# Expert phase: GpSimd takes over the shared-expert squaring of every batch, and the head-square step is split into two halves

A Trainium2 kernel in raw Bass, reviewed for correctness before it was run.

## The reference

~~~python
import numpy as np
import jax
import jax.numpy as jnp
def _softmax(x, axis=-1):
    return jax.nn.softmax(x, axis=axis)
def _gelu(x):
    return jax.nn.gelu(x, approximate=True)
def _silu(x):
    return jax.nn.silu(x)
def _sigmoid(x):
    return jax.nn.sigmoid(x)
def _layernorm(x, axis=-1, eps=1e-05):
    m = jnp.mean(x, axis=axis, keepdims=True)
    v = jnp.var(x, axis=axis, keepdims=True)
    return (x - m) / jnp.sqrt(v + eps)
def _scatter_add(tgt, idx, src, axis=0):
    return tgt.at[idx].add(src)
def _segment_sum(src, seg, n):
    return jax.ops.segment_sum(src, seg, n)
kernel_name = 'mk_seq_preln_d1_jaxref_r8_6cd500'
def setup_inputs(seed: int=0):
    np.random.seed(seed)
    _w = jnp.asarray
    def _L0_attn_setup():
        import jax, jax.numpy as jnp
        import numpy as np
        import math
        E = 256
        H = 16
        HD = E // H // 2
        DEPTH = 12
        LAMBDA_INIT = 0.8 - 0.6 * math.exp(-0.3 * DEPTH)
        key = jax.random.key(seed)
        ks = jax.random.split(key, 9)
        s = 0.02
        return {'x': jax.random.normal(ks[0], (2, 256, E), jnp.float32), 'Wq': jax.random.normal(ks[1], (E, E), jnp.float32) * s, 'Wk': jax.random.normal(ks[2], (E, E), jnp.float32) * s, 'Wv': jax.random.normal(ks[3], (E, E), jnp.float32) * s, 'Wo': jax.random.normal(ks[4], (E, E), jnp.float32) * s, 'lq1': jax.random.normal(ks[5], (HD,), jnp.float32) * 0.1, 'lk1': jax.random.normal(ks[6], (HD,), jnp.float32) * 0.1, 'lq2': jax.random.normal(ks[7], (HD,), jnp.float32) * 0.1, 'lk2': jax.random.normal(ks[8], (HD,), jnp.float32) * 0.1}
    _L0_attn_in = _L0_attn_setup()
    def _L0_ffn_setup():
        import jax, jax.numpy as jnp
        import numpy as np
        HIDDEN = 256
        MOE_INTER = 128
        SHARED_INTER = 512
        N_EXPERTS = 16
        TOP_K = 2
        N_GROUP = 4
        TOPK_GROUP = 2
        NORM_TOPK_PROB = True
        ROUTED_SCALING = 1.0
        def relu2(x):
            r = jax.nn.relu(x)
            return r * r
        def _get_topk_indices(scores, e_bias):
            T, E = scores.shape
            s = scores + e_bias[None, :]
            gsz = E // N_GROUP
            group_scores = jax.lax.top_k(s.reshape(T, N_GROUP, gsz), 2)[0].sum(-1)
            group_idx = jax.lax.top_k(group_scores, TOPK_GROUP)[1]
            group_mask = jnp.zeros((T, N_GROUP), dtype=bool).at[jnp.arange(T)[:, None], group_idx].set(True)
            score_mask = jnp.repeat(group_mask, gsz, axis=1)
            masked = jnp.where(score_mask, s, 0.0)
            topk_indices = jax.lax.top_k(masked, TOP_K)[1]
            return jax.lax.stop_gradient(topk_indices)
        def _router(x_flat, router_weight, e_bias):
            logits = jnp.einsum('th,eh->te', x_flat.astype(jnp.float32), router_weight.astype(jnp.float32))
            scores = jax.nn.sigmoid(logits)
            topk_indices = _get_topk_indices(scores, e_bias)
            topk_weights = jnp.take_along_axis(scores, topk_indices, axis=1)
            if NORM_TOPK_PROB:
                topk_weights = topk_weights / (topk_weights.sum(-1, keepdims=True) + 1e-20)
            return (topk_indices, topk_weights * ROUTED_SCALING)
        key = jax.random.key(seed)
        ks = jax.random.split(key, 6)
        s = 0.02
        hidden_states = jax.random.normal(ks[0], (1, 256, HIDDEN), dtype=jnp.float32)
        router_weight = jax.random.normal(ks[1], (N_EXPERTS, HIDDEN), dtype=jnp.float32) * s
        e_bias = jnp.zeros((N_EXPERTS,), dtype=jnp.float32)
        w_up = jax.random.normal(ks[2], (N_EXPERTS, HIDDEN, MOE_INTER), dtype=jnp.float32) * s
        w_down = jax.random.normal(ks[3], (N_EXPERTS, MOE_INTER, HIDDEN), dtype=jnp.float32) * s
        shared_up = jax.random.normal(ks[4], (HIDDEN, SHARED_INTER), dtype=jnp.float32) * s
        shared_down = jax.random.normal(ks[5], (SHARED_INTER, HIDDEN), dtype=jnp.float32) * s
        return {'hidden_states': hidden_states, 'router_weight': router_weight, 'e_bias': e_bias, 'w_up': w_up, 'w_down': w_down, 'shared_up': shared_up, 'shared_down': shared_down}
    _L0_ffn_in = _L0_ffn_setup()
    _d = {'L0_attn_x': _L0_attn_in['x'], 'L0_attn_Wq': _L0_attn_in['Wq'], 'L0_attn_Wk': _L0_attn_in['Wk'], 'L0_attn_Wv': _L0_attn_in['Wv'], 'L0_attn_Wo': _L0_attn_in['Wo'], 'L0_attn_lq1': _L0_attn_in['lq1'], 'L0_attn_lk1': _L0_attn_in['lk1'], 'L0_attn_lq2': _L0_attn_in['lq2'], 'L0_attn_lk2': _L0_attn_in['lk2'], 'L0_ffn_router_weight': _L0_ffn_in['router_weight'], 'L0_ffn_e_bias': _L0_ffn_in['e_bias'], 'L0_ffn_w_up': _L0_ffn_in['w_up'], 'L0_ffn_w_down': _L0_ffn_in['w_down'], 'L0_ffn_shared_up': _L0_ffn_in['shared_up'], 'L0_ffn_shared_down': _L0_ffn_in['shared_down']}
    _x0 = _d['L0_attn_x']
    _d['L0_attn_x'] = jax.random.normal(jax.random.fold_in(jax.random.key(seed), 1), (4, 512, 256), dtype=_x0.dtype)
    del _x0
    return _d
def reference(L0_attn_x, L0_attn_Wq, L0_attn_Wk, L0_attn_Wv, L0_attn_Wo, L0_attn_lq1, L0_attn_lk1, L0_attn_lq2, L0_attn_lk2, L0_ffn_router_weight, L0_ffn_e_bias, L0_ffn_w_up, L0_ffn_w_down, L0_ffn_shared_up, L0_ffn_shared_down):
    def _L0_attn_ref(x, Wq, Wk, Wv, Wo, lq1, lk1, lq2, lk2):
        import jax, jax.numpy as jnp
        import numpy as np
        import math
        E = 256
        H = 16
        HD = E // H // 2
        DEPTH = 12
        LAMBDA_INIT = 0.8 - 0.6 * math.exp(-0.3 * DEPTH)
        b, t, e = x.shape
        scaling = HD ** (-0.5)
        q = (x @ Wq).reshape(b, t, 2 * H, HD).transpose(0, 2, 1, 3) * scaling
        k = (x @ Wk).reshape(b, t, 2 * H, HD).transpose(0, 2, 1, 3)
        v = (x @ Wv).reshape(b, t, H, 2 * HD).transpose(0, 2, 1, 3)
        scores = jnp.einsum('bhqd,bhkd->bhqk', q, k)
        causal = jnp.triu(jnp.full((t, t), -jnp.inf, dtype=jnp.float32), 1)
        aw = jax.nn.softmax((scores + causal).astype(jnp.float32), axis=-1)
        lam = jnp.exp(jnp.sum(lq1 * lk1)) - jnp.exp(jnp.sum(lq2 * lk2)) + LAMBDA_INIT
        aw = aw.reshape(b, H, 2, t, t)
        aw = aw[:, :, 0] - lam * aw[:, :, 1]
        attn = jnp.einsum('bhqk,bhkd->bhqd', aw, v)
        attn = attn * jax.lax.rsqrt(jnp.mean(attn * attn, axis=-1, keepdims=True) + 1e-05)
        attn = attn * (1.0 - LAMBDA_INIT)
        attn = attn.transpose(0, 2, 1, 3).reshape(b, t, H * 2 * HD)
        return attn @ Wo
    def _L0_ffn_ref(hidden_states, router_weight, e_bias, w_up, w_down, shared_up, shared_down):
        import jax, jax.numpy as jnp
        import numpy as np
        HIDDEN = 256
        MOE_INTER = 128
        SHARED_INTER = 512
        N_EXPERTS = 16
        TOP_K = 2
        N_GROUP = 4
        TOPK_GROUP = 2
        NORM_TOPK_PROB = True
        ROUTED_SCALING = 1.0
        def relu2(x):
            r = jax.nn.relu(x)
            return r * r
        def _get_topk_indices(scores, e_bias):
            T, E = scores.shape
            s = scores + e_bias[None, :]
            gsz = E // N_GROUP
            group_scores = jax.lax.top_k(s.reshape(T, N_GROUP, gsz), 2)[0].sum(-1)
            group_idx = jax.lax.top_k(group_scores, TOPK_GROUP)[1]
            group_mask = jnp.zeros((T, N_GROUP), dtype=bool).at[jnp.arange(T)[:, None], group_idx].set(True)
            score_mask = jnp.repeat(group_mask, gsz, axis=1)
            masked = jnp.where(score_mask, s, 0.0)
            topk_indices = jax.lax.top_k(masked, TOP_K)[1]
            return jax.lax.stop_gradient(topk_indices)
        def _router(x_flat, router_weight, e_bias):
            logits = jnp.einsum('th,eh->te', x_flat.astype(jnp.float32), router_weight.astype(jnp.float32))
            scores = jax.nn.sigmoid(logits)
            topk_indices = _get_topk_indices(scores, e_bias)
            topk_weights = jnp.take_along_axis(scores, topk_indices, axis=1)
            if NORM_TOPK_PROB:
                topk_weights = topk_weights / (topk_weights.sum(-1, keepdims=True) + 1e-20)
            return (topk_indices, topk_weights * ROUTED_SCALING)
        orig_shape = hidden_states.shape
        x = hidden_states.reshape(-1, HIDDEN)
        T = x.shape[0]
        topk_indices, topk_weights = _router(x, router_weight, e_bias)
        combine = jnp.zeros((T, N_EXPERTS), dtype=topk_weights.dtype).at[jnp.arange(T)[:, None], topk_indices].add(topk_weights)
        h1 = jnp.einsum('th,ehi->tei', x, w_up)
        a = relu2(h1) * combine[:, :, None]
        routed = jnp.einsum('tei,eih->th', a, w_down)
        shared = relu2(hidden_states @ shared_up) @ shared_down
        return routed.reshape(orig_shape) + shared
    x = L0_attn_x
    x = x + _L0_attn_ref(_layernorm(x, axis=-1), L0_attn_Wq, L0_attn_Wk, L0_attn_Wv, L0_attn_Wo, L0_attn_lq1, L0_attn_lk1, L0_attn_lq2, L0_attn_lk2)
    x = x + _L0_ffn_ref(_layernorm(x, axis=-1), L0_ffn_router_weight, L0_ffn_e_bias, L0_ffn_w_up, L0_ffn_w_down, L0_ffn_shared_up, L0_ffn_shared_down)
    return x
_drawn_inputs = setup_inputs
def setup_inputs(seed=0):
    import zlib
    import numpy as np
    out = dict(_drawn_inputs(seed))
    spreads = {'L0_ffn_e_bias': (0.0, 0.332)}
    factors = {'L0_attn_lq1': 8.0,
     'L0_attn_lk1': 8.0,
     'L0_attn_lq2': 7.392,
     'L0_attn_lk2': 6.792,
     'L0_ffn_router_weight': 4.368,
     'L0_ffn_w_up': 3.076,
     'L0_ffn_w_down': 2.812}
    for name, (base, spread) in spreads.items():
        noise = np.random.default_rng([zlib.crc32(name.encode()), seed]).standard_normal(out[name].shape)
        drawn = base * np.exp(spread * noise) if base else spread * noise
        out[name] = jnp.asarray(drawn.astype(out[name].dtype))
    for name, factor in factors.items():
        out[name] = (out[name] * factor).astype(out[name].dtype)
    return out
~~~

## The kernel before

This version passed the check below.

Parts that the change does not touch are left out, as marked.

~~~python
import math
from contextlib import ExitStack
from collections import namedtuple
import concourse.bass as bass
from concourse import mybir
F32 = mybir.dt.float32
F32R = mybir.dt.float32r
BF16 = mybir.dt.bfloat16
ALU = mybir.AluOpType
ACT = mybir.ActivationFunctionType
AX = mybir.AxisListType
P = 128
LAMBDA_INIT = 0.8 - 0.6 * math.exp(-0.3 * 12)
EPS = 1e-5
GROUPS = 4
MASKED = -2.0e38
FAR = -1.0e30
class Shapes:
    pass
class Tensors:
    pass
def named(found):
    return namedtuple("Named", sorted(found))(**found)
def allocator(nc, stack, where, block=""):
    def tensor(name, shape, dt=F32):
        where[name] = stack.enter_context(nc.sbuf_tensor(block + name, list(shape), dt))
    def banks(name, n):
        where[name] = [stack.enter_context(nc.psum_tensor(f"{block}{name}{i}", [P, 512], F32))
                                for i in range(n)]
    def sems(names):
        for name in names.split():
            where[name] = stack.enter_context(nc.semaphore(block + name))
# ... lines 33 to 43 left out
def matmul3(pe, o, w, m, start=True, stop=True):
    pe.matmul(o, w[0], m[1], start=start, stop=False)
    pe.matmul(o, w[1], m[0], start=False, stop=False)
    return pe.matmul(o, w[0], m[0], start=False, stop=stop)
def entries(buf, first, n):
    return buf[:, bass.ds(first, n), :]
def entry(buf, at):
# ... lines 51 to 64 left out
PARTS_STORED = (4 * 2 + 1) * 16
STORED_EARLY = 2
# ... lines 67 to 78 left out
STEP_LOADS = 1 + 4
def project(nc, D, K, S):
    B, T, E, TB, KC, G, HD, VD, VW = D.B, D.T, D.E, D.TB, D.KC, D.G, D.HD, D.VD, D.VW
    made = {}
    with ExitStack() as st:
# ... lines 84 to 102 left out
        w_loaded = [st.enter_context(nc.semaphore(f"w_loaded{n}")) for n in range(4)]
        x_loaded = [st.enter_context(nc.semaphore(f"x_loaded{n}")) for n in range(TB + B - 1)]
# ... lines 105 to 107 left out
        M = named(made)
        LN_STEPS = 2 * TB
        block = st.enter_context(nc.Block())
        @block.sync
        def _(sp):
            for b in range(B):
                for t in range(TB) if b == 0 else (None,):
                    tiles = slice(t, t + 1) if b == 0 else slice(b * TB, (b + 1) * TB)
                    sp.dma_start(M.x[:, tiles], S.x.rearrange("b (t p) e -> p (b t) e", p=P)[:, tiles]
                                 ).then_inc(x_loaded[t if b == 0 else TB - 1 + b], 16)
            def store(b):
                sp.wait_ge(M.ph_ready, 4 * b + 4)
# ... lines 120 to 132 left out
        def _(act):
# ... lines 134 to 137 left out
            def high(n):
                act.wait_ge(w_loaded[n], 16)
                act.copy(M.w_h[:, n] if n < 3 else K.wo_h[:, :, :], M.w_raw[:, n]).then_inc(M.w_high, 1)
            def spread(b):
                act.wait_ge(M.var_ready, b + 1)
# ... lines 143 to 149 left out
            def parts_high(b):
                for c in range(4):
                    act.wait_ge(M.qk_done, 4 * b + c + 1)
                    act.activation(entry(K.part_h, 4 * b + c), M.ps_qk[c][:, :], ACT.Copy,
                                   scale=D.SCALE if c < KC else 1.0).then_inc(M.ph_ready, 1)
            def values(b):
                act.wait_ge(M.v_done, b + 3)
                for t in range(TB):
                    act.copy(K.v_stage[:, bass.ds(b, 1), :, t, :, 0:VD].rearrange("p o g h d -> p (o g) h d"),
                             M.ps_v[t // 2][:, (t % 2) * E:(t % 2 + 1) * E].rearrange(
                                 "p (g h d) -> p g h d", g=G, d=VD)).then_inc(M.v_copied, 1)
            act.activation(M.table[:, :], K.eps_col[:, :], ACT.Sqrt).then_inc(M.table_in, 1)
            for n in range(3):
# ... lines 163 to 180 left out
        def _(pool):
# ... lines 182 to 192 left out
            def low(n):
                high_half = M.w_h[:, n] if n < 3 else K.wo_h[:, :, :]
                low_half = M.w_l[:, n] if n < 3 else K.wo_l[:, :, :]
                pool.wait_ge(M.w_high, n + 1)
                pool.tensor_tensor(low_half, M.w_raw[:, n], high_half.bitcast(F32),
# ... lines 198 to 215 left out
        def _(dve):
            def x_tile(b, t):
                return entry(M.x, b * TB + t)
            def norm(b):
                for t in range(TB):
                    if isinstance(b, int) and b == 0:
                        dve.wait_ge(x_loaded[t], 16)
                    dve.bn_stats(M.stats[:, t, :], x_tile(b, t)).then_inc(M.dve_step, 1)
                dve.wait_ge(M.dve_step, LN_STEPS * b + TB)
                stand(dve, M.passed)
                for t in range(TB):
                    dve.bn_aggr(M.mv[:, t, :], M.stats[:, t, :]).then_inc(
                        M.var_ready if t == TB - 1 else M.dve_step, 1)
                dve.wait_ge(M.std_ready, b + 1)
                dve.reciprocal(M.rstd[:, :], M.std[:, :]).then_inc(M.dve_step, 1)
                dve.wait_ge(M.dve_step, LN_STEPS * b + 2 * TB)
                dve.wait_ge(M.xT_turned, b + 1)
                for t in range(TB):
                    dve.tensor_scalar(M.xn[:, t, :], x_tile(b, t), M.mv[:, t, 0:1],
                                      M.rstd[:, t:t + 1], ALU.subtract, ALU.mult).then_inc(M.xn_ready, 1)
            def turned_low(b):
                for c in range(KC):
# ... lines 238 to 241 left out
            def parts_low(b):
                for c in range(4):
                    dve.wait_ge(M.ph_ready, 4 * b + c + 1)
                    dve.scalar_tensor_tensor(entry(K.part_l, 4 * b + c), M.ps_qk[c][:, :],
                                             D.SCALE if c < KC else 1.0,
                                             entry(K.part_h, 4 * b + c).bitcast(F32), ALU.mult,
                                             ALU.subtract).then_inc(M.pl_ready, 1)
            norm(0)
# ... lines 250 to 259 left out
            pairs = M.lam_in[:, :, :].rearrange("p (a two) d -> p a two d", two=2)
            link(dve.tensor_tensor(M.lam_pr[:, :, :], pairs[:, :, 0, :], pairs[:, :, 1, :], ALU.mult))
            dve.tensor_reduce(M.lam_sum[:, :], M.lam_pr[:, :, :], AX.X, ALU.add).then_inc(M.lam_dot, 1)
            dve.wait_ge(M.lam_exped, 1)
# ... lines 264 to 266 left out
        def _(pe):
# ... lines 268 to 288 left out
                    ins.then_inc(M.qk_done, 1)
            def values(b, j):
                pe.wait_ge(M.w_low, 3)
                pe.wait_ge(M.v_copied, 4 * b + 4)
                for t in range(TB):
                    for c in range(KC):
                        ins = matmul3(pe, M.ps_v[t // 2][:, (t % 2) * E:(t % 2 + 1) * E],
                                      [x[:, KC * j + c, t * P:(t + 1) * P] for x in (M.xT_h, M.xT_l)],
                                      [w[:, 2, c, :] for w in (M.w_h, M.w_l)],
                                      start=c == 0, stop=c == KC - 1)
                ins.then_inc(M.v_done, 1)
            def pair(b, last=False):
                for j in range(2):
                    queries_keys(b + j, j)
                    if not (last and j == 1):
                        turn(b + j + 1)
                    values(b + j, j)
            turn(0)
            with pe.Fori(0, B // 2 - 1) as r:
                pair(2 * r)
            pair(B - 2, last=True)
def mix_tensors(D, tensor):
    H = D.G * 2 * D.TB
    tensor("square", [P, H, D.VD])
    tensor("mean_sq", [P, H])
    tensor("head_std", [P, H])
    tensor("head_rstd", [P, H])
    tensor("normed", [P, D.TB, D.E])
    tensor("stats", [P, D.TB, 6])
    tensor("mv", [P, D.TB, 2])
    tensor("std", [P, D.TB])
    tensor("rstd", [P, D.TB])
def heads_T(K, low, c):
    return K.q_ring[:, 0, 2 * low + c, :]
def rows_T(K, b, low, c):
    return K.q_ring[:, bass.ds(1 + b % 2, 1), 2 * low + c, :].rearrange("p o t -> p (o t)")
def square(pool, D, K, M, b):
    heads = entries(K.attn, b * D.G, D.G).rearrange("p g (x d) -> p (g x) d", d=D.VD)
    pool.tensor_tensor(M.square[:, :, :], heads, heads, ALU.mult).then_inc(K.squared, 1)
def head_spread(act, D, K, M, b):
    act.wait_ge(K.mean_ready, b + 1)
    act.activation(M.head_std[:, :], M.mean_sq[:, :], ACT.Sqrt, bias=K.eps_col[:, 0:1],
                   scale=1.0 / D.VD).then_inc(K.head_std_ready, 1)
def heads_high(act, D, K, M, b):
    act.wait_ge(K.heads_turned, b + 1)
    for c in range(D.KC):
        act.copy(heads_T(K, 0, c), M.ps_t[c][:, :]).then_inc(K.aTh_ready, 1)
def spread(act, D, K, M, b):
    act.wait_ge(K.var_ready, b + 1)
    act.activation(M.std[:, :], M.mv[:, :, 1], ACT.Sqrt, bias=K.eps_col[:, 0:1]
                   ).then_inc(K.std_ready, 1)
def rows_high(act, D, K, M, b):
    act.wait_ge(K.rows_turned, b + 2)
    for c in range(D.KC):
        act.copy(rows_T(K, b, 0, c), M.ps_t[c][:, :]).then_inc(K.xTh_ready, 1)
def mean_square(dve, D, K, M, b):
    dve.wait_ge(K.squared, b + 1)
    dve.tensor_reduce(M.mean_sq[:, :], M.square[:, :, :], AX.X, ALU.add).then_inc(K.mean_ready, 1)
def head_scale(dve, D, K, M, b):
    link = chained(dve, K.dve_step, D.MIX_STEPS * b)
    dve.wait_ge(K.head_std_ready, b + 1)
    link(dve.reciprocal(M.head_rstd[:, :], M.head_std[:, :]))
    link(dve.tensor_scalar(M.head_rstd[:, :], M.head_rstd[:, :], 1.0 - LAMBDA_INIT, None, ALU.mult))
def norm_heads(dve, D, K, M, b):
    dve.wait_ge(K.rows_turned, b + 1)
    heads = entries(K.attn, b * D.G, D.G).rearrange("p g (t h d) -> p g t h d", t=D.TB, d=D.VD)
    scale = M.head_rstd[:, :].rearrange("p (g t h) -> p g t h", t=D.TB, h=2)
    for t in range(D.TB):
        dve.tensor_tensor(M.normed[:, t, :].rearrange("p (g h d) -> p g h d", g=D.G, d=D.VD),
                          heads[:, :, t], scale[:, :, t].unsqueeze(3).to_broadcast([P, D.G, 2, D.VD]),
                          ALU.mult).then_inc(K.heads_normed, 1)
def heads_low(dve, D, K, M, b):
    for c in range(D.KC):
        dve.wait_ge(K.aTh_ready, D.KC * b + c + 1)
        dve.tensor_tensor(heads_T(K, 1, c), M.ps_t[c][:, :], heads_T(K, 0, c).bitcast(F32),
                          ALU.subtract).then_inc(K.aTl_ready, 1)
def add_rows(dve, D, K, M, b):
    dve.wait_ge(K.x_loaded, 16 * b + 16)
    dve.wait_ge(K.projected, b + 1)
    for pair in range(2):
        rows = entries(K.x_sb, b * D.TB + 2 * pair, 2).rearrange("p t e -> p (t e)")
        dve.tensor_tensor(rows, rows, M.ps_x[pair][:, :], ALU.add).then_inc(K.dve_step, 1)
def row_stats(dve, D, K, M, b):
    base = D.MIX_STEPS * b + 2
    dve.wait_ge(K.dve_step, base + 2)
    stand(dve, M.passed)
    for t in range(D.TB):
        dve.bn_stats(M.stats[:, t, :], entry(K.x_sb, b * D.TB + t)).then_inc(K.dve_step, 1)
    dve.wait_ge(K.dve_step, base + 2 + D.TB)
    stand(dve, M.passed)
    for t in range(D.TB):
        dve.bn_aggr(M.mv[:, t, :], M.stats[:, t, :]).then_inc(
            K.var_ready if t == D.TB - 1 else K.dve_step, 1)
def norm_rows(dve, D, K, M, b):
    dve.wait_ge(K.std_ready, b + 1)
# ... lines 384 to 386 left out
    for t in range(D.TB):
        dve.tensor_scalar(M.normed[:, t, :], entry(K.x_sb, b * D.TB + t), M.mv[:, t, 0:1],
                          M.rstd[:, t:t + 1], ALU.subtract, ALU.mult).then_inc(K.rows_normed, 1)
def rows_low(dve, D, K, M, b):
    for c in range(D.KC):
# ... lines 392 to 417 left out
def attend(nc, D, K, S):
    T, TB, VD, VW, SH, ROWS, HD, STEPS = D.T, D.TB, D.VD, D.VW, D.SH, D.ROWS, D.HD, D.STEPS
    RING, E, KC, NS, NX = D.RING, D.E, D.KC, D.NS, D.NX
    ROUNDS = STEPS // RING
    made = {}
    with ExitStack() as st:
# ... lines 424 to 429 left out
        tensor("recip", [P, 2, TB, 2, 2])
        tensor("first", [P, TB, 2, VD])
        tensor("second", [P, TB, 2, VD])
        tensor("neg_max", [P, TB, SH])
        tensor("neg_max2", [P, TB, 2, SH], F32R)
        made["ps_s"] = st.enter_context(nc.psum_tensor("ps_s", [P, 2, 2, 512], F32))
# ... lines 436 to 440 left out
        weights_loaded = [st.enter_context(nc.semaphore(f"weights_loaded{j}")) for j in range(2)]
        m_loaded = [st.enter_context(nc.semaphore(f"m_loaded{j}")) for j in range(RING)]
        sems("passed pv_zeroed s_filled exp_done max_filled max_read max_step max_halves m_turned "
             "m_copied weights_high weights_low cut_done pv_stage pv_copied out_turned acc_stored recip_step recip_ready parts_ready mixed")
        M = named(made)
# ... lines 446 to 451 left out
        CHUNKS = 5
        WEIGHT_ROUNDS = NX // RING
        FILLS = [(3, [s]) for s in range(SH)] + [(2, [s]) for s in range(SH)] + [(1, [0, 1]), (1, [2, 3])] \
            + [(0, list(range(SH)))]
        NF = len(FILLS)
        block = st.enter_context(nc.Block())
        @block.sync
        def _(sp):
            def load_weights(n, j):
                sp.wait_ge(M.weights_low, n + 1)
                up, down = M.weights[:, j % 2, 0:E], M.weights[:, j % 2, E:2 * E]
                if isinstance(n, int):
                    sources = S.shared_up[:, n * P:(n + 1) * P], S.shared_down[n * P:(n + 1) * P, :]
                else:
                    e = bass.ds(n - NS, 1)
                    sources = (S.w_up[e].rearrange("o a i -> (o a) i"), S.w_down[e].rearrange("o i e -> (o i) e"))
                sp.dma_start(up.rearrange("p (c i) -> p c i", c=KC), sources[0].rearrange("(c p) i -> p c i", p=P)
# ... lines 469 to 478 left out
            def step(i, j, last=False, weights=True):
                if not (last and j > 0):
                    sp.wait_ge(M.pv_stage, 3 * i + 3)
                    load_v(sp, K, S, i + RING - 1, (j - 1) % RING)
                if not (last and j == RING - 1):
                    load_max(i + 1, (j + 1) % RING)
                if weights:
                    load_weights(i, j)
                if not last:
                    sp.wait_ge(M.s_filled, CHUNKS * i + CHUNKS)
                    load_kq(sp, D, K, S, i + RING, j)
# ... lines 490 to 507 left out
        def _(pool):
# ... lines 509 to 520 left out
            def mix(i, j):
# ... lines 522 to 524 left out
                for n, o in enumerate((M.first, M.second)):
                    pool.tensor_tensor(o[:, :, :, :], pv[:, :, :, n, 0:VD],
                                       M.recip[:, j % 2, :, :, n].unsqueeze(3).to_broadcast([P, TB, 2, VD]),
                                       ALU.mult).then_inc(M.parts_ready, 1)
                pool.wait_ge(M.parts_ready, 2 * i + 2)
                pool.tensor_tensor(entry(K.attn, i), M.first[:, :, :, :].rearrange("p t h d -> p (t h d)"),
                                   M.second[:, :, :, :].rearrange("p t h d -> p (t h d)"), ALU.add
                                   ).then_inc(M.mixed, 1)
            def step(i, j, first=False, weights=True):
# ... lines 534 to 542 left out
                stand(pool, M.passed)
                halves = M.probs[:, 4].rearrange("p n (a q) -> p (n a) q", a=2)
                cut(halves[:, :, 0:P])
                if not first:
# ... lines 547 to 616 left out
        def _(dve):
# ... lines 618 to 620 left out
            def reduce(i, j, f, first=False):
# ... lines 622 to 625 left out
                dve.tensor_reduce(M.neg_max[:, tile, heads[0]:heads[-1] + 1],
                                  M.ps_m[(NF * j + f) % 2][:, 0:len(heads) * (tile + 1) * P]
                                  .rearrange("p (s k) -> p s k", s=len(heads)),
                                  AX.X, ALU.max, negate=True).then_inc(M.max_read, 1)
            def halves(i, first=False):
                dve.wait_ge(M.max_read, NF * i + NF + 2)
                if not first:
# ... lines 633 to 638 left out
            def store(i, j):
# ... lines 640 to 650 left out
                odd = r.rearrange("p t h two -> p (t h) two")[:, :, 1]
                dve.tensor_scalar(odd, odd, K.neg_lam[:, 0:1], None, ALU.mult).then_inc(M.recip_ready, 1)
            def step(i, j, first=False, last=False):
                ahead = not (last and j >= RING - 2)
# ... lines 655 to 686 left out
        def _(pe):
# ... lines 688 to 720 left out
            def pv(i, j, stage, tiles=None):
# ... lines 722 to 725 left out
                for kb in tiles or ((0,), (1, 3), (2,))[stage]:
                    for s in range(SH):
                        u = {0: s // 2, 1: 2 + s // 2, 2: 4, 3: 2 + s // 2}[kb]
                        n, _, _, col = [c for c in chunk(u) if c[1] == s and c[2] == kb][0]
                        ins = pe.matmul(M.ps_pv[0][32 * s:32 * s + VW, kb * P:T],
                                        K.v_ring[:, j, kb, s // 2, :],
# ... lines 732 to 741 left out
            def step(i, j, first=False, last=False):
                ahead = not (last and j >= RING - 2)
                if ahead:
                    pe.wait_ge(K.kq_loaded[(j + 2) % RING], 16 * STEP_LOADS * (rounds[0] + (j + 2) // RING + 1))
# ... lines 746 to 750 left out
                more(0)
                if not first:
                    pv(i - 1, (j - 1) % RING, 2)
                more(1)
                if not (last and j == RING - 1):
                    pe.wait_ge(M.m_copied, i + 1)
                    pe.wait_ge(M.acc_stored, i + 1)
# ... lines 758 to 760 left out
                scores(i, j, 2)
                if not first:
                    if not (last and j == RING - 1):
                        pe.wait_ge(M.m_copied, i + 2)
                    pe.wait_ge(M.acc_stored, i + 1)
                    turn_out(i - 1)
                more(3)
                if last and j == 2:
                    pe.wait_ge(M.max_read, NF * STEPS + 2)
                    turn_heads(pe, D, K, M, 0)
# ... lines 771 to 780 left out
                more(9, 10)
                if last and j == 2:
                    project_heads(pe, D, K, M, 0)
            for i in range(2):
# ... lines 785 to 802 left out
def experts(nc, D, K, S):
    B, T, E, TB, KC, G, VD, NE, NX, NS = D.B, D.T, D.E, D.TB, D.KC, D.G, D.VD, D.NE, D.NX, D.NS
    GS = NE // GROUPS
    made = {}
    with ExitStack() as st:
# ... lines 808 to 834 left out
        weight_loaded = [st.enter_context(nc.semaphore(f"weight_loaded{j}")) for j in range(4)]
# ... lines 836 to 838 left out
        M = named(made)
        def later(what, b, n, last):
            if n < NX:
                what(b, n)
            elif not last:
                what(b + 1, n - NX)
        def activate(eng, b, n):
            k = NX * b + n
            if n < NS:
                eng.wait_ge(M.relu_done, k + 1 + 2)
                eng.wait_ge(M.low_done, k + 1)
                left = M.relu[:, n % 2, :]
            else:
                eng.wait_ge(M.weighted, NE * b + n - NS + 1 + 4)
                left = M.act[:, n % 2, :]
            eng.tensor_tensor(M.act[:, n % 2, :], left, M.relu[:, n % 2, :], ALU.mult
                              ).then_inc(M.act_done, 1)
        def low(eng, b, n):
            k = NX * b + n
            eng.wait_ge(M.high_done, k + 1 + 2)
            eng.wait_ge(M.down_done, k + 1)
# ... lines 860 to 863 left out
        def _(sp):
# ... lines 865 to 878 left out
            store_comb(0)
            def batch(b, first=False, last=False):
                for e in range(NE):
                    load_weight(b, e)
                    if e == 4 and not first:
                        store_out(b - 1, 0)
                        store_out(b - 1, 1)
                if not last:
                    store_comb(b + 1)
            batch(0, first=True)
            with sp.Fori(1, B - 1) as b:
                batch(b)
            batch(B - 1, last=True)
            store_out(B - 1, 0)
            store_out(B - 1, 1)
            sp.wait_ge(M.y_stored, 16 * 2 * B + 16)
        @block.gpsimd
        def _(pool):
            pool.sem_inc(M.weighted, 4)
            pool.sem_inc(M.y_stored, 16)
            pool.sem_inc(M.comb_turned, 1)
            pool.sem_inc(M.comb_stored, 16)
            pool.sem_inc(M.relu_done, 2)
            pool.sem_inc(M.out_copied, KC)
            def weigh(b, n):
                e = n - NS
                k = NX * b + n
                pool.wait_ge(M.relu_done, k + 1 + 2)
                pool.wait_ge(weight_loaded[e % 4], 16 * ((NE // 4) * b + e // 4 + 1))
                pool.wait_ge(M.low_done, k + 1)
                pool.tensor_tensor(M.act[:, n % 2, :], M.relu[:, n % 2, :], M.weight[:, e % 4, :],
                                   ALU.mult).then_inc(M.weighted, 1)
            pool.memset(M.rw_h[:, :, :].bitcast(F32), 0.0).then_inc(M.rw_zeroed, 1)
            pool.memset(M.rw_l[:, :, :].bitcast(F32), 0.0).then_inc(M.rw_zeroed, 1)
            for e in range(NE):
                pool.memset(M.order[:, e:e + 1], float(NE - e)).then_inc(M.order_set, 1)
            def next_square(b):
                pool.wait_ge(K.mean_ready, b + 1)
                square(pool, D, K, M, b + 1)
            def shared(b):
                activate(pool, b, 0)
                for n in range(NS):
                    if n + 1 < NS:
                        activate(pool, b, n + 1)
                    low(pool, b, n)
                    if n == 1:
                        next_square(b)
            def batch(b, first=False, last=False):
                if first:
                    shared(b)
                elif not last:
                    next_square(b)
                for n in range(NS, NX):
                    weigh(b, n)
            batch(0, first=True)
            with pool.Fori(1, B - 1) as b:
                batch(b)
            batch(B - 1, last=True)
        @block.scalar
        def _(act):
            act.sem_inc(M.low_done, 2)
            act.sem_inc(M.down_done, 2)
            act.sem_inc(M.act_done, 2)
            act.sem_inc(M.out_turned, 2)
            def copy_logits(b):
                act.wait_ge(M.logits_done, b + 1)
                act.copy(M.logitsT[:, :], M.ps_x[0][0:NE, :]).then_inc(M.logits_copied, 1)
            def score(b):
                act.wait_ge(M.logits_turned, b + 1)
                act.activation(M.score[:, :, :].rearrange("p t e -> p (t e)"),
                               M.ps_x[1][:, 0:TB * NE], ACT.Sigmoid).then_inc(M.scored, 1)
            def copy_comb(b):
                act.wait_ge(M.comb_turned, b + 2)
                act.wait_ge(M.comb_stored, 16 * b + 16)
                act.copy(M.combT[:, :], M.ps_x[0][0:NE, :]).then_inc(K.comb_copied, 1)
            def relu(b, n):
                k = NX * b + n
                act.wait_ge(M.up_done, k + 1)
                act.wait_ge(M.act_done, k + 1)
                act.activation(M.relu[:, n % 2, :], M.ps_h[n % 2][:, :], ACT.Relu).then_inc(M.relu_done, 1)
            def high(b, n):
                k = NX * b + n
                act.wait_ge(M.act_done, k + 1 + 2)
                act.wait_ge(M.down_done, k + 1)
                act.copy(M.act_h[:, n % 2, :], M.act[:, n % 2, :]).then_inc(M.high_done, 1)
            def copy_out(b):
                act.wait_ge(M.down_done, NX * b + NX + 2)
                act.wait_ge(M.out_turned, 2 * b + 2)
                for c in range(KC):
# ... lines 968 to 977 left out
            def batch(b, first=False, last=False):
                for n in range(NX):
                    later(relu, b, n + 2, last)
                    later(high, b, n + 1, last)
                    if first and n == 2:
                        copy_comb(0)
                        head_spread(act, D, K, M, 1)
                    if not last:
                        if n == 1 and not first:
                            head_spread(act, D, K, M, b + 1)
                        if n == 4:
# ... lines 989 to 1005 left out
        def _(dve):
            STEPS = D.MIX_STEPS
            def over(x, n):
                return x[:, :].unsqueeze(2).to_broadcast([P, TB, n])
            def top(link, vals, n, hot):
                key = M.top_key[:, :, 0:n]
                link(dve.tensor_reduce(M.top_val[:, :], vals, AX.X, ALU.max))
                link(dve.tensor_tensor(key, vals, over(M.top_val, n), ALU.is_equal))
                link(dve.tensor_tensor(key, key, M.order[:, 0:n].unsqueeze(1).to_broadcast([P, TB, n]), ALU.mult))
                link(dve.tensor_reduce(M.top_val[:, :], key, AX.X, ALU.max))
                link(dve.tensor_tensor(hot, key, over(M.top_val, n), ALU.is_equal))
            def top_one(link, vals, n, hot):
                top(link, vals, n, hot)
                link(dve.scalar_tensor_tensor(vals, hot, FAR, vals, ALU.mult, ALU.add))
            def top_other(link, vals, n, hot, both):
                top(link, vals, n, hot)
                link(dve.tensor_tensor(both, both, hot, ALU.add))
            def route(b, part):
# ... lines 1024 to 1027 left out
                if part == 0:
# ... lines 1029 to 1037 left out
                    link(dve.tensor_copy(M.group_mask[:, :, :], M.group_score[:, :, :]))
                elif part == 1:
                    top_one(link, M.group_mask[:, :, :], GROUPS, groups[0])
                elif part == 2:
                    top_other(link, M.group_mask[:, :, :], GROUPS, groups[1], groups[0])
                    link(dve.tensor_tensor(
                        M.biased[:, :, :].rearrange("p t (g k) -> p t g k", g=GROUPS),
                        M.biased[:, :, :].rearrange("p t (g k) -> p t g k", g=GROUPS),
                        groups[0].unsqueeze(3).to_broadcast([P, TB, GROUPS, GS]), ALU.mult))
                elif part == 3:
                    top_one(link, M.biased[:, :, :], NE, chosen)
                elif part == 4:
                    top_other(link, M.biased[:, :, :], NE, other, chosen)
                else:
                    link(dve.tensor_tensor(chosen, chosen, M.score[:, :, :], ALU.mult))
                    link(dve.tensor_reduce(M.top_val[:, :], chosen, AX.X, ALU.add))
                    link(dve.tensor_scalar(M.top_val[:, :], M.top_val[:, :], 1e-20, None, ALU.add))
                    link(dve.reciprocal(M.top_val[:, :], M.top_val[:, :]))
                    dve.wait_ge(M.comb_turned, b + 1)
                    dve.tensor_tensor(M.comb[:, :, :], chosen, over(M.top_val, NE), ALU.mult
                                      ).then_inc(M.comb_ready, 1)
            def add_out(b, pair):
                dve.wait_ge(M.out_turned, 2 * b + pair + 1 + 2)
                dve.wait_ge(M.y_stored, 32 * b + 16)
                rows = entries(K.x_sb, b * TB + 2 * pair, 2)
                dve.tensor_tensor(M.y[:, pair].rearrange("p t e -> p (t e)"),
                                  rows.rearrange("p t e -> p (t e)"), M.ps_t[pair][:, :], ALU.add
                                  ).then_inc(K.y_ready, 1)
            dve.sem_inc(M.high_done, 2)
            dve.wait_ge(M.rw_high, 1)
            dve.tensor_tensor(M.rw_l[:, :, 0:NE], M.ps_x[0][:, 0:KC * NE].rearrange("p (c e) -> p c e", c=KC),
                              M.rw_h[:, :, 0:NE].bitcast(F32), ALU.subtract).then_inc(M.rw_low, 1)
            dve.wait_ge(M.order_set, NE)
            dve.wait_ge(K.router_loaded, 32)
            for part in range(6):
                route(0, part)
            def batch(b, first=False, last=False):
                for n in range(NX):
                    if not (first and n + 1 < NS):
                        later(lambda b, n: low(dve, b, n), b, n + 1, last)
                    if not (first and n + 2 < NS):
                        later(lambda b, n: activate(dve, b, n), b, n + 2, last)
                    if n in (1, 2) and not first:
                        add_out(b - 1, n - 1)
                    if not last:
                        if n == 0:
                            mean_square(dve, D, K, M, b + 1)
                        if n == 2:
                            head_scale(dve, D, K, M, b + 1)
                        if n == 3:
                            norm_heads(dve, D, K, M, b + 1)
                        if n == 4:
                            heads_low(dve, D, K, M, b + 1)
                        if n == 6:
                            add_rows(dve, D, K, M, b + 1)
                        if n == 7:
                            row_stats(dve, D, K, M, b + 1)
                        if n == 9:
                            norm_rows(dve, D, K, M, b + 1)
                        if n == 10:
                            rows_low(dve, D, K, M, b + 1)
                        if 13 <= n < 19:
                            route(b + 1, n - 13)
            batch(0, first=True)
            with dve.Fori(1, B - 1) as b:
                batch(b)
            batch(B - 1, last=True)
            add_out(B - 1, 0)
            add_out(B - 1, 1)
        @block.tensor
        def _(pe):
            def logits(b):
                pe.wait_ge(K.xTl_ready, KC * b + KC)
                pe.wait_ge(K.var_ready, b + 1)
                for c in range(KC):
                    ins = matmul3(pe, M.ps_x[0][:, :], [w[:, c, :] for w in (M.rw_h, M.rw_l)],
                                  [rows_T(K, b, low, c) for low in range(2)],
                                  start=c == 0, stop=c == KC - 1)
# ... lines 1116 to 1128 left out
            def up(b, n):
                pe.wait_ge(M.relu_done, NX * b + n + 1)
                for c in range(KC):
                    ins = matmul3(pe, M.ps_h[n % 2][:, :], [w[:, n, c * P:(c + 1) * P] for w in (K.ffn_h, K.ffn_l)],
# ... lines 1133 to 1135 left out
            def down(b, n):
                if n == 0:
                    pe.wait_ge(M.out_copied, KC * b + KC)
                pe.wait_ge(M.low_done, NX * b + n + 1 + 2)
                for c in range(KC):
                    ins = matmul3(pe, M.ps_o[c][:, :],
                                  [w[:, n, E + c * P:E + (c + 1) * P] for w in (K.ffn_h, K.ffn_l)],
                                  [a[:, n % 2, :] for a in (M.act_h, M.act_l)],
                                  start=n == 0, stop=n == NX - 1)
                ins.then_inc(M.down_done, 1)
            def turn_out(b, pair):
# ... lines 1147 to 1163 left out
            def batch(b, first=False, last=False):
                for n in range(NX):
                    later(up, b, n + 2, last)
                    if not first and n < 2:
                        turn_out(b - 1, n)
                    if first and n == 3:
                        turn_comb(0)
                    if not last:
                        if n == 4:
                            turn_heads(pe, D, K, M, b + 1)
# ... lines 1174 to 1190 left out
def layer_kernel(nc, x, wq, wk, wv, wo, lq1, lk1, lq2, lk2, router_w, e_bias, w_up, w_down,
                 shared_up, shared_down, out):
    D, S = Shapes(), Tensors()
    kept = {}
    D.B, D.T, D.E = x.shape
    D.HD = lq1.shape[0]
    D.VD = 2 * D.HD
    D.VW = D.VD + 1
    D.KC = D.E // P
    D.TB = D.T // P
# ... lines 1201 to 1203 left out
    D.STEPS = D.B * D.G
    D.NE = router_w.shape[0]
    D.NS = shared_up.shape[1] // P
    D.NX = D.NS + D.NE
    D.SCALE = D.HD ** -0.5
    assert D.KC == 2 and D.TB == 4 and D.ROWS == 32 and w_up.shape[2] == P and D.STEPS % 4 == 0 and D.NS == 4 and D.B == 4
    S.x, S.wq, S.wk, S.wv, S.wo, S.lq1, S.lk1, S.lq2, S.lk2 = x, wq, wk, wv, wo, lq1, lk1, lq2, lk2
    S.router_w, S.e_bias, S.w_up, S.w_down = router_w, e_bias, w_up, w_down
# ... lines 1212 to 1214 left out
    S.q = nc.dram_tensor("q_halves", [D.STEPS, D.SH, D.HD, 3, D.T], F32R, kind="Internal").ap()
    S.k = nc.dram_tensor("k_halves", [D.STEPS, D.SH, D.HD, 3, D.T], F32R, kind="Internal").ap()
    S.v = nc.dram_tensor("values", [D.STEPS, P, D.TB * 2 * D.VW], F32, kind="Internal").ap()
    S.comb = nc.dram_tensor("comb_rows", [D.NE, D.B * D.T], F32, kind="Internal").ap()
    with ExitStack() as ctx:
        tensor, _, _ = allocator(nc, ctx, kept)
        tensor("attn", [P, D.STEPS, D.TB * 2 * D.VD])
        tensor("ident", [P, P])
        tensor("wo_h", [P, D.KC, D.E], F32R)
        tensor("wo_l", [P, D.KC, D.E], F32R)
        tensor("ffn_h", [P, D.NX, 2 * D.E], F32R)
        tensor("ffn_l", [P, D.NX, 2 * D.E], F32R)
        tensor("eps_col", [P, 1])
        tensor("neg_lam", [P, 1])
        with ExitStack() as attention:
# ... lines 1230 to 1240 left out
            for name in ("x_loaded squared mean_ready head_std_ready dve_step heads_normed heads_turned "
                         "aTh_ready aTl_ready projected var_ready std_ready rows_normed rows_turned "
                         "xTh_ready xTl_ready y_ready comb_copied router_loaded").split():
                kept[name] = attention.enter_context(nc.semaphore("mix_" + name))
            tensor("rw_raw", [D.NE, D.E])
            tensor("bias", [P, D.NE])
            kept["parts_stored"] = attention.enter_context(nc.semaphore("parts_stored"))
            for name in ("kq_loaded", "v_loaded"):
                kept[name] = [attention.enter_context(nc.semaphore(f"{name}{j}")) for j in range(D.RING)]
            K = named(kept)
# ... lines 1251 to 1253 left out
_INS = ['L0_attn_x', 'L0_attn_Wq', 'L0_attn_Wk', 'L0_attn_Wv', 'L0_attn_Wo', 'L0_attn_lq1', 'L0_attn_lk1',
        'L0_attn_lq2', 'L0_attn_lk2', 'L0_ffn_router_weight', 'L0_ffn_e_bias', 'L0_ffn_w_up',
        'L0_ffn_w_down', 'L0_ffn_shared_up', 'L0_ffn_shared_down']
def kernel(**inputs):
# ... lines 1258 to 1263 left out
    for name in _INS:
        a = _np.ascontiguousarray(inputs[name])
        arrays[f"in_{name}_dram"] = a
        args.append(nc.dram_tensor(f"in_{name}_dram", a.shape, _mybir.dt.from_np(a.dtype), kind="ExternalInput").ap())
    shape = inputs['L0_attn_x'].shape
    out = nc.dram_tensor("out_0_dram", shape, _mybir.dt.float32, kind="ExternalOutput").ap()
    layer_kernel(nc, *args, out)
# ... lines 1271 to 1273 left out
~~~

## The change

In every batch after the first, the squared-ReLU product for the four shared expert blocks moves from the Vector engine to GpSimd, which already does this work in batch 0. This takes load off the Vector engine at the start of each batch. The square of the next batch's attention heads is cut into two halves that are placed before the first two of those products, so that GpSimd does not hold up the expert pipeline with one long instruction. `K.squared` therefore counts two per batch, and `mean_square` waits for both.

~~~diff
--- before.py
+++ after.py
@@ -321,11 +321,14 @@
 def heads_T(K, low, c):
     return K.q_ring[:, 0, 2 * low + c, :]
 def rows_T(K, b, low, c):
     return K.q_ring[:, bass.ds(1 + b % 2, 1), 2 * low + c, :].rearrange("p o t -> p (o t)")
-def square(pool, D, K, M, b):
-    heads = entries(K.attn, b * D.G, D.G).rearrange("p g (x d) -> p (g x) d", d=D.VD)
-    pool.tensor_tensor(M.square[:, :, :], heads, heads, ALU.mult).then_inc(K.squared, 1)
+def square(pool, D, K, M, b, halves=(0, 1)):
+    n = D.G // 2
+    for h in halves:
+        heads = entries(K.attn, b * D.G + h * n, n).rearrange("p g (x d) -> p (g x) d", d=D.VD)
+        x = M.square.shape[1] // 2
+        pool.tensor_tensor(M.square[:, h * x:(h + 1) * x, :], heads, heads, ALU.mult).then_inc(K.squared, 1)
 def head_spread(act, D, K, M, b):
     act.wait_ge(K.mean_ready, b + 1)
     act.activation(M.head_std[:, :], M.mean_sq[:, :], ACT.Sqrt, bias=K.eps_col[:, 0:1],
                    scale=1.0 / D.VD).then_inc(K.head_std_ready, 1)
@@ -341,9 +344,9 @@
     act.wait_ge(K.rows_turned, b + 2)
     for c in range(D.KC):
         act.copy(rows_T(K, b, 0, c), M.ps_t[c][:, :]).then_inc(K.xTh_ready, 1)
 def mean_square(dve, D, K, M, b):
-    dve.wait_ge(K.squared, b + 1)
+    dve.wait_ge(K.squared, 2 * b + 2)
     dve.tensor_reduce(M.mean_sq[:, :], M.square[:, :, :], AX.X, ALU.add).then_inc(K.mean_ready, 1)
 def head_scale(dve, D, K, M, b):
     link = chained(dve, K.dve_step, D.MIX_STEPS * b)
     dve.wait_ge(K.head_std_ready, b + 1)
@@ -911,24 +914,27 @@
             pool.memset(M.rw_h[:, :, :].bitcast(F32), 0.0).then_inc(M.rw_zeroed, 1)
             pool.memset(M.rw_l[:, :, :].bitcast(F32), 0.0).then_inc(M.rw_zeroed, 1)
             for e in range(NE):
                 pool.memset(M.order[:, e:e + 1], float(NE - e)).then_inc(M.order_set, 1)
-            def next_square(b):
+            def next_square(b, half):
                 pool.wait_ge(K.mean_ready, b + 1)
-                square(pool, D, K, M, b + 1)
+                square(pool, D, K, M, b + 1, halves=(half,))
             def shared(b):
                 activate(pool, b, 0)
                 for n in range(NS):
                     if n + 1 < NS:
                         activate(pool, b, n + 1)
                     low(pool, b, n)
-                    if n == 1:
-                        next_square(b)
+                    if n < 2:
+                        next_square(b, n)
             def batch(b, first=False, last=False):
                 if first:
                     shared(b)
-                elif not last:
-                    next_square(b)
+                else:
+                    for n in range(NS):
+                        if n < 2 and not last:
+                            next_square(b, n)
+                        activate(pool, b, n)
                 for n in range(NS, NX):
                     weigh(b, n)
             batch(0, first=True)
             with pool.Fori(1, B - 1) as b:
@@ -1074,10 +1080,10 @@
             def batch(b, first=False, last=False):
                 for n in range(NX):
                     if not (first and n + 1 < NS):
                         later(lambda b, n: low(dve, b, n), b, n + 1, last)
-                    if not (first and n + 2 < NS):
-                        later(lambda b, n: activate(dve, b, n), b, n + 2, last)
+                    if NS <= n + 2 < NX:
+                        activate(dve, b, n + 2)
                     if n in (1, 2) and not first:
                         add_out(b - 1, n - 1)
                     if not last:
                         if n == 0:
~~~

## The check

The check is the build for the chip, then a run in the instruction-level simulator with its race detector on. The run must end, and the outputs must be finite and agree with the reference within bounds. The ways it can end:

A. it passes
B. a data race: two accesses to the same memory (SBUF, PSUM or DRAM) that nothing orders, a PSUM bank conflict among them
C. a semaphore race: a wait that different increments can meet, or an increment or clear that is not ordered with a wait and can change what the wait sees
D. deadlock or hang: instructions wait on each other for ever, whether the build finds the cycle, the simulator stops, or the run times out
E. NaN or inf turns up in an output or on the way
F. wrong values: finite, but they differ from the reference by more than the check allows
G. a read of memory that was never written or still holds another tile's data, or an access out of bounds
H. the build refuses the kernel: no space, an operand or instruction that the hardware rules do not allow, or a check of the builder such as low-precision accumulation
I. the chip stops the program with an error

## The review, before the run

Constants: NS = 4, NE = 16, NX = 20, B = 4. Let k = NX*b + n be the global block index.

**`act_done` across the batch boundary (least trusted).** The semaphore starts at 2 (`act.sem_inc(M.act_done, 2)`), and each `activate` adds one. `high` reads it as a position: `act.wait_ge(M.act_done, k + 1 + 2)` is meant to say that block k is finished. That holds only if the increments arrive in block order.

Before the change, the Vector engine did every activate from block 4 on, so its program order kept the count in order. Now the producer changes twice per batch.

Handover from GpSimd to Vector, block 3 to 4: the Vector `activate(b, 4)` waits on `M.weighted`. GpSimd raises that in `weigh(b, 4)`, which follows `activate(b, 3)` in its own stream. This is ordered.

Handover from Vector to GpSimd, block 19 to 20: GpSimd's `activate(1, 0)` has two waits.
- `relu_done >= 23` means 2 plus relu 0..20. `relu(20)` itself waits `act_done >= 21`, which is 2 plus activates 0..18.
- `low_done >= 21` means 2 plus low 0..18.

Neither wait requires Vector's `activate(0, 19)`. On Vector that instruction comes directly after `low(0, 18)`, the very step that releases GpSimd. GpSimd's earlier `weigh(0, 19)` precedes both instructions but does not order one against the other. `next_square` waits only on `mean_ready >= b + 1`, reached early in the previous batch. ACT's program order before `relu(20)` reaches only `high(18)`.

So activates 19 and 20 are concurrent increments of one semaphore from two engines. The Trainium skill's "Trainium Architecture — The Big Picture" says engines run in parallel and synchronize only through semaphores. `high(0, 19)` waits for 22. The count stands at 21 after block 18, so either increment can make it 22.

If GpSimd's came first, ACT would copy `M.act[:, 1, :]` while Vector still multiplies it in place. `relu(21)`, which also waits for 22, could overwrite `M.relu[:, 1, :]` while Vector reads it. The same gap recurs at 39/40 and 59/60.

Vector is likely to finish first in simulated time: it is faster per element, and GpSimd has a half square to do first except in the last batch. The values may therefore be right, but nothing enforces that order. A race detector should object to the semaphore.

**`squared`.** Each batch now adds 2, and `mean_square` waits `2 * b + 2`. A default call to `square` also adds 2. Counts agree.

**Square halves.** With G = 8, each half takes 4 groups of 2*TB heads, which is 32 of 64 rows of `M.square`. The halves are disjoint and cover the tensor. Both wait for the previous `mean_square`. Safe.

**`act` and `relu` slots on GpSimd.** Slot n % 2 is rewritten only after `low_done >= k + 1`, so low(k-2) is done. `relu_done >= k + 3` covers the input. Safe.

**`low_done` producers.** GpSimd does lows 0..3 in batch 0 only. `weigh(0, 4)` follows `low(0, 3)` and gates Vector. This is unchanged and ordered.

**Coverage of blocks.** Vector does 4..19 under `NS <= n + 2 < NX`, and GpSimd does 0..3 in every batch. No block is missing or done twice.

**Deadlock.** Vector's `low(b, 1)` needs GpSimd's `activate(b, 1)`. That needs relu(k+1) and low(k-1), where k now names block 0 of the batch, and both come from the preceding batch's iterations. `mean_square(b + 1)` needs the second half square, which GpSimd issues after `activate(b, 0)`. No cycle was found.

**Engine rules and numerics.** GpSimd touches SBUF only, and batch 0 already ran the same instruction form there. The arithmetic is unchanged.

A repair would make GpSimd's first activate wait for block k-1, or give the two producers separate semaphores.

Chances: A 10%, B 8%, C 75%, D 3%, E 0.5%, F 1.5%, G 0.5%, H 1%, I 0.5%.
Forecast: C.

## The result

The version failed with a semaphore race.

~~~text
SemaphoreRace: Pool (I-4854) increments semaphore 210:experts_act_done from 22 to 23 and is not ordered after Activation (I-5225)'s wait for it >= 22, which can be met by DVE (I-5836) (incremented it to 22) and also by this update: on hardware the wait may pass after either.
~~~

## The repair

A later version passed the same check. Against the failing version:

~~~diff
--- before.py
+++ after.py
@@ -927,18 +927,20 @@
                     if n < 2:
                         next_square(b, n)
             def batch(b, first=False, last=False):
                 if first:
                     shared(b)
                 else:
                     for n in range(NS):
                         if n < 2 and not last:
                             next_square(b, n)
+                        if n == 0:
+                            pool.wait_ge(M.act_done, NX * b + 2)
                         activate(pool, b, n)
                 for n in range(NS, NX):
                     weigh(b, n)
             batch(0, first=True)
             with pool.Fori(1, B - 1) as b:
                 batch(b)
             batch(B - 1, last=True)
         @block.scalar
         def _(act):
~~~

## Why

**The cause.** The change gives `M.act_done` a new change of producer. Before it, DVE did every `activate` from block 4 of batch 0 onwards, so one engine's program order kept the count in block order. After it, `if NS <= n + 2 < NX:` leaves DVE blocks 4 to 19 of each batch, and the new `activate(pool, b, n)` gives GpSimd blocks 0 to 3 of batches 1 to 3. Blocks 19 and 20, counted over all batches, now add to the same semaphore from two engines.

**The arithmetic.** The semaphore starts at 2 and each `activate` adds 1. After blocks 0 to 18 it stands at 21. DVE's block 19 should make 22, and GpSimd's block 20 should make 23. Those are the numbers in the message: DVE "incremented it to 22", and Pool goes "from 22 to 23".

GpSimd's `activate(1, 0)` has k = 20 and two waits:
- `relu_done >= 23` needs relus 0 to 20. `relu` of block 20 waits for `act_done >= 21`, which blocks 0 to 18 supply, and for `up_done >= 21`; `up` of block 20 in turn waits for `relu_done >= 21`, which relus 0 to 18 supply.
- `low_done >= 21` needs lows 0 to 18. DVE issues `low(0, 18)` just before `activate(0, 19)`, so this wait does not cover block 19.

GpSimd's own `weigh(0, 19)` releases DVE's `activate(0, 19)` but does not make GpSimd wait for it. Either engine could therefore take the count from 21 to 22. In the run DVE did, but the checker reports that Pool's update could meet the same wait.

Two ACT waits in the printed code ask for 22: `act.wait_ge(M.act_done, k + 1 + 2)` in `high` of block 19, and `act.wait_ge(M.act_done, k + 1)` in `relu` of block 21. `high` comes first in ACT's stream. The message does not say which of them I-5225 is.

**The repair.** `pool.wait_ge(M.act_done, NX * b + 2)`, guarded by `if n == 0:`, removes the fault. For b = 1 it waits for 22, the start value plus all twenty activates of batch 0. GpSimd's block 20 cannot run before DVE's block 19 has been counted, so 22 can come only from DVE. For b = 2 and 3 the values are 42 and 62, which close the same gap at blocks 39/40 and 59/60.

This cures the fault and does not just silence the check: it orders the two producers. Only block 0 of a batch needs it, because blocks 1 to 3 follow in GpSimd's own order. Block 4 on DVE waits for `M.weighted`, raised by `weigh(b, 4)` after `activate(b, 3)`.

The wait closes no cycle. DVE's `activate(0, 19)` needs `weigh(0, 19)`, which stands earlier in GpSimd's stream than the new wait.

**Not involved.** The halved `square`, the wait `2 * b + 2` on `K.squared`, and the placing of `next_square` are unchanged by the repair, and the later version passed with them.

**Not settled.** No run shows GpSimd arriving first, or whether the failing version's outputs were right. The message covers one handover; the later two follow from the code but were not reported. Separate semaphores for the two producers could be another cure (not run).

## On a chip

It could do harm: if GpSimd's block 20 finished before DVE's block 19, ACT could pass its wait for 22 and copy `M.act[:, 1, :]` before DVE has finished writing it, which could give wrong values without an error. This rests on the code and on the Trainium skill's page "Trainium Architecture — The Big Picture", which says that engines run in parallel and synchronize only through semaphores. No run shows that order happening; in the simulated run DVE came first.

## The review in hindsight

The review named the semaphore, the two blocks and the values before the run, and chose the right letter.

The deciding step was to treat `act_done` as a count that stands for a position, then to ask at each change of producer what orders the last increment of one engine before the first of the other. It worked both waits of `activate(1, 0)` back to their sources and found that each stops at block 18: "Neither wait requires Vector's `activate(0, 19)`."

It also separated the safe handover (block 3 to 4, through `M.weighted`) from the unsafe one (19 to 20). It did not let the likely arrival order decide: "nothing enforces that order". The run bore this out, since DVE did arrive first and the check still failed. The first repair it proposed, a wait by GpSimd's first activate for block k-1, is what the later version does. No real flaw shows against the evidence.

## What to carry to other kernels

When work moves from one engine to another and both increment one counting semaphore, list every change of producer, loop-trip boundaries included. At each where either engine's increment could meet the same wait, show what orders the last increment of the old producer before the first of the new one. Work each existing wait back to the last block it covers: here both stopped one block short. That the right engine happens to arrive first does not help, because the race checker asks which updates could meet the wait.
